# A change to a kernel

A Trainium2 kernel in raw Bass. Each change is traced through the code before it is run; then its result is given, and at the end why.

## The inputs

The reference program's inputs, by name, type and shape:

~~~text
x: float32 [6250, 256]
src: int32 [100000]
dst: int32 [100000]
edge_weight: float32 [100000]
L0_gnn_eps: float32 [1]
L0_gnn_W1: float32 [256, 256]
L0_gnn_b1: float32 [256]
L0_gnn_g1: float32 [256]
L0_gnn_be1: float32 [256]
L0_gnn_W2: float32 [256, 256]
L0_gnn_b2: float32 [256]
L0_gnn_g2: float32 [256]
L0_gnn_be2: float32 [256]
L0_ffn_Wr: float32 [256, 8]
L0_ffn_br: float32 [8]
L0_ffn_ln_g: float32 [8, 256]
L0_ffn_ln_b: float32 [8, 256]
L0_ffn_W1: float32 [8, 256, 1024]
L0_ffn_b1: float32 [8, 1024]
L0_ffn_W2: float32 [8, 1024, 256]
L0_ffn_b2: float32 [8, 256]
L1_gnn_c1_w1: float32 [256, 256]
L1_gnn_c1_b1: float32 [256]
L1_gnn_c1_w2: float32 [256, 256]
L1_gnn_c1_b2: float32 [256]
L1_gnn_c1_g: float32 [256]
L1_gnn_c1_b: float32 [256]
L1_gnn_bn1_g: float32 [256]
L1_gnn_bn1_b: float32 [256]
L1_gnn_c2_w1: float32 [256, 256]
L1_gnn_c2_b1: float32 [256]
L1_gnn_c2_w2: float32 [256, 256]
L1_gnn_c2_b2: float32 [256]
L1_gnn_c2_g: float32 [256]
L1_gnn_c2_b: float32 [256]
L1_gnn_bn2_g: float32 [256]
L1_gnn_bn2_b: float32 [256]
L1_ffn_sW1: float32 [256, 256]
L1_ffn_sb1: float32 [256]
L1_ffn_sW2: float32 [256, 128]
L1_ffn_sb2: float32 [128]
L1_ffn_sW3: float32 [128, 256]
L1_ffn_sb3: float32 [256]
L1_ffn_eW1: float32 [4, 256, 128]
L1_ffn_eb1: float32 [4, 128]
L1_ffn_eW2: float32 [4, 128, 64]
L1_ffn_eb2: float32 [4, 64]
L1_ffn_eW3: float32 [4, 64, 256]
L1_ffn_eb3: float32 [4, 256]
L1_ffn_gW: float32 [256, 4]
L1_ffn_gb: float32 [4]
~~~

## The kernel

This version passes the check below. Parts that the changes do not touch are left out, as marked.

~~~python
from contextlib import ExitStack
import numpy as np
import concourse.bass as bass
from concourse import mybir
F32 = mybir.dt.float32
I32 = mybir.dt.int32
I16 = mybir.dt.int16
BF16 = mybir.dt.bfloat16
ALU = mybir.AluOpType
ACT = mybir.ActivationFunctionType
AX = mybir.AxisListType
P = 128
N = 6250
D = 256
KD = D // P
NB = 50
FULL = N // P
REST = N - FULL * P
BLK = 2 * P
NJ = NB // 2
LAST = N - (NJ - 1) * BLK
EDGES = 100000
SRC, DST, WEIGHT = range(3)
EPT = 784
G = 4
NG = EPT // G
GE = G * P
GR = NG // 2
RING = 7
LEAD = 3
UN = 6
LR = RG = 3
COPIES = 3
MSG = LR * G * D
X_PART = 16
PROW = 6 * 2 * GE + 17 * D
SUM_ROWS = NB * P + P
ZERO = 17 * D
# ... lines 39 to 50 left out
def take(eng, sem, n=1):
    eng.wait_ge(sem, n)
    eng.sem_inc(sem, -n)
def chain(eng, ins, sem):
    ins.then_inc(sem, 1)
    take(eng, sem)
# ... lines 57 to 61 left out
        def sb(what, shape, dt=F32):
            return ctx.enter_context(nc.sbuf_tensor(f"{tag}_{what}", shape, dt))
        def sem(what):
            used.append(nc.alloc_semaphore(f"{tag}_{what}"))
            return used[-1]
# ... lines 67 to 70 left out
def flat(t):
    return t[:].rearrange("p a b -> p (a b)")
def carve(area, start, shape):
    size = int(np.prod(shape))
    v = area[:, start:start + size]
    if len(shape) == 2:
        v = v.rearrange("p (a b) -> p a b", b=shape[1])
    if len(shape) == 3:
        v = v.rearrange("p (a b c) -> p a b c", b=shape[1], c=shape[2])
    return v
# ... lines 81 to 83 left out
def prepare(nc, c, a):
    def run(block, sb, sem):
        af = flat(c.A)
# ... lines 87 to 91 left out
        at = 3 * size + ZERO
        turned = [af[0:GR, at + i * size:at + (i + 1) * size] for i in range(3)]
# ... lines 94 to 102 left out
        list_turned, list_copied = sem("list_turned"), sem("list_copied")
        range_ready, range_spread = sem("range_ready"), sem("range_spread")
        half_ready, half_out, zero_made, blank = sem("half_ready"), sem("half_out"), sem("zero_made"), sem("blank")
        def load_x(eng, lo, hi, part):
            eng.dma_start(c.X[:, lo:hi, :], a["x"][lo * P:hi * P, :].rearrange("(t p) d -> p t d", p=P)).then_inc(c.x_in[part], 16)
        @block.sync
        def _(sp):
            full = EDGES // GE
            even = (full - GR) // 16 * 16
            for i in order:
                sp.dma_start(raw[i][0:GR, 0:GE], a[names[i]][0:GR * GE].rearrange("(r e) -> r e", e=GE)).then_inc(edges_in[i], 16)
            for n, i in enumerate(order):
                e = a[names[i]]
                sp.wait_ge(pads, n + 1)
                sp.dma_start(raw[i][0:even, GE:2 * GE],
                             e[GR * GE:(GR + even) * GE].rearrange("(r e) -> r e", e=GE)).then_inc(edges_in[i], 16)
                sp.dma_start(raw[i][even:full - GR, GE:2 * GE],
                             e[(GR + even) * GE:full * GE].rearrange("(r e) -> r e", e=GE)).then_inc(edges_in[i], 16)
                sp.dma_start(raw[i][full - GR:full - GR + 1, GE:GE + EDGES % GE],
                             e[full * GE:EDGES].rearrange("(r e) -> r e", r=1)).then_inc(edges_in[i], 16)
            sp.dma_start(c.eps[:], a["L0_gnn_eps"][None, :].to_broadcast([P, 1])).then_inc(c.eps_in, 16)
# ... lines 124 to 136 left out
        @block.scalar
        def _(act):
            act.wait_ge(zero_made, 1)
# ... lines 140 to 148 stand in the diff
            pool.memset(c.upper[:], 1.0).then_inc(made, 1)
            pool.memset(c.ones[:], 1.0).then_inc(made, 1)
            pool.memset(zero[:], 0.0).then_inc(zero_made, 1)
# ... lines 152 to 154 left out
            pool.affine_select(out=c.ident[:], in_=c.ident[:], compare_op=ALU.not_equal, fill=1.0,
# ... lines 156 to 167 left out
            for lo, hi in ((0, 96), (96, REST)):
                pool.dma_start(c.X[lo:hi, FULL, :], a["x"][FULL * P + lo:FULL * P + hi, :]).then_inc(c.x_in[3], 16)
            pool.wait_ge(consts, 5)
        @block.tensor
        def _(pe):
            pe.wait_ge(consts, 1)
            for n, i in enumerate(order):
                pe.wait_ge(floats, n + 1)
                for h in range(2):
# ... lines 177 to 179 left out
                    mm.then_inc(list_turned, 1)
# ... lines 181 to 184 left out
        def _(dve):
            tt, ts = dve.tensor_tensor, dve.tensor_scalar
            dve.memset(raw[DST][:, GE:2 * GE], N - 1).then_inc(pads, 1)
            dve.memset(raw[SRC][:, GE:2 * GE], 0).then_inc(v, 1)
# ... lines 189 to 235 left out
            ts(other, row_of, -1.0, spare[:, 0:1], ALU.mult, ALU.add).then_inc(v, 1)
            dve.wait_ge(range_spread, 1)
            dve.tensor_copy(c.dst_ranges[:], c.ps[6][:, 0:NG * 2]).then_inc(v, 1)
            ts(first_node[:], first, float(P), None, ALU.mult).then_inc(v, 1)
# ... lines 240 to 242 left out
def load_w(eng, c, slot, w_dram):
    eng.dma_start(c.w[slot][:], w_dram.rearrange("(k p) n -> p k n", p=P)).then_inc(c.w_in[slot], 16)
def lanes_of(c, h):
    return flat(c.T)[:, MSG:MSG + LR * GE // 2].bitcast(I16).rearrange("p (h e) -> p h e", h=LR)[:, h % LR, :]
def load_lane(eng, c, g, h):
    eng.dma_start(lanes_of(c, h), c.src_dram[bass.ds(g * GE, GE)][None, :].to_broadcast([P, GE])).then_inc(c.lane_in[h], 16)
def scattered_sum(nc, c, a):
    LOOPS, TAIL = NG // UN, NG % UN
    NS = UN * G
    assert NS % COPIES == 0 and UN % 2 == 0 and UN % LR == 0
    def run(block, sb, sem):
        tf = flat(c.T)
        msg = carve(tf, 0, (LR * G, D))
        at = MSG + LR * GE // 2
# ... lines 257 to 263 left out
        goal, idx = sb("goal", [P, LR, G]), sb("idx", [P, LR, G], I32)
        rest = sb("rest", [P, G])
        out, mix = [c.ps[0:2], c.ps[2:4]], c.ps[4:7]
        rings = lambda name: [sem(f"{name}{h}") for h in range(LR)]
        three = lambda name: [sem(f"{name}{s}") for s in range(3)]
        v, small = sem("v"), sem("small")
# ... lines 270 to 272 left out
        fetched, out_free = pair(sem, "fetched"), pair(sem, "out_free")
        msg_ready, msg_free = rings("msg_ready"), rings("msg_free")
        added = [sem(f"added{n}") for n in range(NS)]
# ... lines 276 to 281 stand in the diff
            for t in tiles:
                act.activation(c.X[:, t, :], c.X[:, t, :], ACT.Identity, bias=minus_mean[:, t:t + 1]).then_inc(centred, 1)
        def tiles_of(eng, g):
            _, (lo, hi) = nc.values_load_multi_w_load_instructions(
                c.dst_ranges[0:1, bass.ds(g * 2, 2)], engines=[eng], min_val=0, max_val=FULL + 1,
                skip_runtime_bounds_check_because=CLAMPED)
# ... lines 288 to 297 stand in the diff
            for g in range((LOOPS - 1) * UN, NG):
                if g + 1 < NG:
                    ahead_of((g + 1) // UN, (g + 1) % UN)
                now(g // UN, g % UN)
        @block.sync
        def _(sp):
            def lane(i, h):
                take(sp, lane_free[h % LR])
# ... lines 306 to 310 left out
            with sp.Fori(1, LOOPS) as i:
                for h in range(UN):
                    lane(i, h)
            for h in range(TAIL):
                lane(LOOPS, h)
            sp.wait_ge(cols, 1)
            for lo, w, at in ((0, KD, 0), (KD * E8, KD, KD), (2 * KD * E8, KH, 2 * KD)):
                sp.dma_start(c.expert_dram[:, :, at:at + w].rearrange("e p w -> p e w"),
                             c.pcol[:, P + lo:P + lo + E8 * w].rearrange("p (e w) -> p e w", w=w)).then_inc(record_out, 16)
# ... lines 320 to 341 stand in the diff
            for h in range(TAIL):
                add_rows(LOOPS, h)
            for n in range(NS):
                pool.wait_ge(added[n], 16 * (LOOPS + (n < TAIL * G)))
        @block.scalar
        def _(act):
# ... lines 348 to 354 left out
            def ahead_of(i, h):
                lo, _ = tiles_of(mybir.EngineType.Activation, i * UN + h)
                scale_mix(lo, h % 2)
            def now(i, h):
                s, r = h % 2, h % LR
                lo, hi = tiles_of(mybir.EngineType.Activation, i * UN + h)
                with act.If(lo + 1 < hi):
                    with act.Fori(lo + 1, hi) as b:
                        scale_mix(within(b), 2)
                take(act, msg_free[r], G)
                take(act, goal_ready[r])
                act.copy(idx[:, r, :], goal[:, r, :])
                take(act, fetched[s])
                for q in range(2):
                    ins = act.activation(msg[:, r * G + q * 2:r * G + q * 2 + 2, :].rearrange("p j d -> p (j d)"), out[s][q][:], ACT.Copy)
                chain(act, ins, small)
# ... lines 371 to 376 stand in the diff
            centre(act, late_act)
            root(act, go, done, c.rstd)
            for s in range(3):
                act.sem_inc(coef_free[s], 1)
            for r in range(LR - 1):
                act.sem_inc(msg_free[r], G)
# ... lines 383 to 389 stand in the diff
                take(pe, pick_ready[s])
                take(pe, mix_free[s])
                for j in range(G):
                    mm = pe.matmul(mix[s][:, j * P:(j + 1) * P], picks[s][:, j, :], same[h % LR][:, j, :], start=True, stop=True)
# ... lines 394 to 400 left out
            def ahead_of(i, h):
                mix_picks(h, h % 2)
            def now(i, h):
                s = h % 2
                lo, hi = tiles_of(mybir.EngineType.PE, i * UN + h)
                take(pe, out_free[s])
                rows_of(lo, s, s, True)
                with pe.If(lo + 1 < hi):
                    with pe.Fori(lo + 1, hi) as b:
                        mix_picks(h, 2)
                        rows_of(within(b), s, 2, False)
                pe.matmul(out[s][1][0:32, 2 * D - 1:2 * D], c.blank[:], c.blank[:, 0:1], start=False, stop=True,
                          skip_group_check=True).then_inc(fetched[s], 1)
# ... lines 414 to 420 stand in the diff
            def lane_firsts(i, h):
                g, r = i * UN + h, h % LR
# ... lines 423 to 425 left out
                for j in range(G):
                    ins = dve.scalar_tensor_tensor(same[r][:, j, :], lane[:, j * P:(j + 1) * P], c.edges[:, SRC, bass.ds(g * G + j, 1)],
# ... lines 428 to 432 left out
                tt(goal[:, r, :], moved[:], c.row_of[:, bass.ds(g * G, G)], ALU.add).then_inc(goal_ready[r], 1)
            def pick(g, s, key):
                take(dve, pick_free[s])
                for j in range(G):
                    ins = ts(picks[s][:, j, :], c.iota[:], key(j), c.edges[:, WEIGHT, bass.ds(g * G + j, 1)], ALU.is_equal, ALU.mult)
                ins.then_inc(pick_ready[s], 1)
            def ahead_of(i, h):
                lane_firsts(i, h)
                g = i * UN + h
                pick(g, h % 2, lambda j: c.edges[:, DST, bass.ds(g * G + j, 1)])
            def now(i, h):
                g = i * UN + h
                lo, hi = tiles_of(mybir.EngineType.DVE, g)
                with dve.If(lo + 1 < hi):
                    with dve.Fori(lo + 1, hi) as b:
                        skip = nc.s_assert_within(b - lo, 1, FULL, skip_runtime_bounds_check_because=CLAMPED)
                        chain(dve, ts(rest[:], c.edges[:, DST, bass.ds(g * G, G)], c.first[:, bass.ds(skip, 1)], None, ALU.subtract), v)
                        pick(g, 2, lambda j: rest[:, j:j + 1])
# ... lines 451 to 466 left out
            def statistics():
                for part, n in ((0, X_PART // 4), (1, X_PART // 4), (2, (FULL - 2 * X_PART) // 4), (3, 2)):
                    dve.wait_ge(c.x_in[part], 16 * n)
                    if part == 1:
                        means(early, 0)
                means(late, 1)
                for t in late:
                    if t not in late_act:
                        ts(c.X[:, t, :], c.X[:, t, :], minus_mean[:, t:t + 1], None, ALU.add).then_inc(centred, 1)
                finish_stats(dve, go, done, c, v)
# ... lines 477 to 485 stand in the diff
def begin_stats(dve, act_go, c, v, at):
    st, mean, var, rstd = c.st[:, at], c.mean[:, at], c.var[:, at], c.rstd[:, at]
# ... lines 488 to 493 left out
    dve.tensor_scalar(rstd, var, EPS, None, ALU.add).then_inc(act_go, 1)
def finish_roots(dve, act_done, c, v, at):
    rstd = c.rstd[:, at]
# ... lines 497 to 499 left out
def finish_stats(dve, act_go, act_done, c, v, at=slice(0, NB)):
    begin_stats(dve, act_go, c, v, at)
    finish_roots(dve, act_done, c, v, at)
def norm_block(act, c, out, j):
    for q in range(2):
        t = j * 2 + q
        ins = act.activation(out[:, q, :], tile_at(c.X, t), ACT.Identity,
# ... lines 507 to 514 left out
def segment_sum(nc, c, edges, take_from, add_to, ranges, next_slot, next_w):
    def run(block, sb, sem):
        free = flat(c.A)
        msg = carve(free, 0, (RING * G, D))
        hot = carve(free, RING * G * D, (3, G, P))
        idx, edge = sb("idx", [P, RING, G], I32), sb("edge", [P, RING, 3, G])
# ... lines 521 to 543 left out
        def _(act):
# ... lines 545 to 548 left out
            def scale(q, h):
                act.wait_ge(landed[h], q * (16 * G) + 16 * G)
                for j in range(G):
                    m = msg[:, h * G + j, :]
                    ins = act.activation(m, m, ACT.Identity, scale=edge[:, h, WEIGHT, j:j + 1])
# ... lines 554 to 640 left out
def pair(sem, name):
    return [sem(f"{name}{s}") for s in range(2)]
# ... lines 643 to 645 left out
    at = c.pat[name][0] + skip
    return c.pcol[:, at:at + n]
def turn_to_cols(pe, c, row, turn):
    for s in range(2):
        for k in range(KD):
            mm = pe.transpose(turn[:, k * BLK + s * P:k * BLK + (s + 1) * P], row[:, s, k * P:(k + 1) * P], c.ident[:])
    return mm
def store_cols(act, c, j, src, bias):
    for m in range(KD):
        ins = act.activation(c.T[:, m, bass.ds(j * BLK, BLK)], src[:, m * BLK:(m + 1) * BLK], ACT.Identity,
                             bias=bias[:, m:m + 1])
    return ins
def apply_affine(act, c, out, src, func):
    for m in range(KD):
        ins = act.activation(out[:, m, :], src[:, m, :], func, bias=c.affine[:, 1, m:m + 1], scale=c.affine[:, 0, m:m + 1])
# ... lines 661 to 667 left out
def stats_blocks(dve, c, stats, stored):
    def one(j, n):
        take(dve, stored)
        for m in range(KD):
            ins = dve.bn_stats(stats[:, m, bass.ds(j, 1), :].rearrange("p a s -> p (a s)"), c.T[:, m, bass.ds(j * BLK, n)])
# ... lines 673 to 686 left out
def summed_product(nc, c, w, w_ready, bias, gamma, beta):
    CH = 2
    NC = -(-NJ // CH)
    RC = 4 if COPIES == 3 else 3
# ... lines 691 to 697 stand in the diff
        row_ready, row_free = pair(sem, "row_ready"), pair(sem, "row_free")
        part_in, part_free = ([sem(f"{n}{r}") for r in range(RC)] for n in ("part_in", "part_free"))
        turned, in_t, prod, out_free = pair(sem, "turned"), sem("in_t"), pair(sem, "prod"), pair(sem, "out_free")
        def part_of(j):
            return part[j // CH % RC][:, :, j % CH * 2 * D:(j % CH + 1) * 2 * D]
        @block.sync
        def _(sp):
            def load(n):
                tiles = min(2 * CH, NB - n * 2 * CH)
                for k in range(COPIES):
                    sp.dma_start(part[n % RC][:, k, 0:tiles * D],
                                 c.sum_dram[k][0:NB * P, :].rearrange("(p t) d -> p (t d)", t=NB)[:, n * 2 * CH * D:(n * 2 * CH + tiles) * D]
                                 ).then_inc(part_in[n % RC], 16)
            load(0)
            for n in range(1, NC):
                if n >= RC:
                    take(sp, part_free[n % RC])
                load(n)
        @block.scalar
        def _(act):
            def copy(j):
# ... lines 719 to 726 stand in the diff
                take(act, prod[s])
                chain(act, store_cols(act, c, j, out[s], bias), kept)
                act.sem_inc(out_free[s], 1)
                act.sem_inc(stored, 1)
            copy(0)
            for j in range(NJ):
                if j + 1 < NJ:
                    copy(j + 1)
                store(j)
            root_affine(act, c, go, done)
# ... lines 737 to 750 stand in the diff
                take(pe, out_free[s])
                product_cols(pe, w, cols_block(c, j), out[s]).then_inc(prod[s], 1)
# ... lines 753 to 756 left out
                    turn_sum(j + 1)
                product(j)
# ... lines 759 to 780 stand in the diff
                if j + 2 < NJ:
                    add_up(j + 2)
                if j >= 1:
                    stat(j - 1, BLK)
# ... lines 785 to 787 left out
def aggregate_product(nc, c, w, w_ready, bias, gamma, beta):
    def run(block, sb, sem):
# ... lines 790 to 792 left out
        prod, out_free = pair(sem, "prod"), pair(sem, "out_free")
# ... lines 794 to 819 left out
def norm_product(nc, c, w, w_ready, bias, gamma, beta):
    def run(block, sb, sem):
# ... lines 822 to 840 left out
        def _(dve):
            stat = stats_blocks(dve, c, stats, stored)
            def store(j, s, n=BLK):
                take(dve, prod[s])
                for m in range(KD):
                    ins = dve.tensor_scalar(c.T[:, m, bass.ds(j * BLK, BLK)], out[s][:, m * BLK:(m + 1) * BLK],
# ... lines 847 to 881 left out
        turn = c.ps[0:2]
        ready, free, turned, v = pair(sem, "ready"), pair(sem, "free"), pair(sem, "turned"), sem("v")
# ... lines 884 to 930 left out
        row = [sb(f"row{s}", [P, 2, D]) for s in range(2)]
        rows = c.A
        turn, out = c.ps[0:2], c.ps[2:4]
        w_in, v, go, done, kept, stored = (sem(n) for n in ("w_in", "v", "go", "done", "kept", "stored"))
        h_out, stats_ready, row_free = sem("h_out"), sem("stats_ready"), pair(sem, "row_free")
        row_ready, turned, col_ready, col_free = (pair(sem, n) for n in ("row_ready", "turned", "col_ready", "col_free"))
        prod, out_free, added = pair(sem, "prod"), pair(sem, "out_free"), sem("added")
# ... lines 938 to 983 left out
            def copy(s):
                take(dve, turned[s])
                take(dve, col_free[s])
                dve.sem_inc(row_free[s], 1)
                dve.tensor_copy(col[s][:], turn[s][:].rearrange("p (k n) -> p k n", k=KD)).then_inc(col_ready[s], 1)
# ... lines 989 to 1017 left out
        wr, br = sb("wr", [P, KD, ne]), sb("br", [P, ne])
        row = [sb(f"row{s}", [P, 2, D]) for s in range(2)]
# ... lines 1020 to 1022 left out
        logit, prob, eid, cand, pick1, pick2 = (carve(work, i * n3, (NB, ne)) for i in range(6))
        small = [carve(work, 6 * n3 + i * NB, (NB,)) for i in range(12)]
        top, total, p1, p2, first, q1, q2 = small[:7]
        tot, cum, cum2, pos = (carve(work, 3600 + i * n3, (NB, ne)) for i in range(4))
        turn, lg = c.ps[0:2], c.ps[2:4]
        w_in, v, go, done, mlp_in = (sem(n) for n in ("w_in", "v", "go", "done", "mlp_in"))
        row_ready, turned, col_ready, col_free, lg_ready = (pair(sem, n) for n in ("row_ready", "turned", "col_ready", "col_free", "lg_ready"))
# ... lines 1030 to 1035 left out
        idx = sb("idx", [P, NB, 2]) if moe else None
# ... lines 1037 to 1153 left out
            def copy(s):
                take(dve, turned[s])
                dve.sem_inc(row_free[s], 1)
                if not moe:
                    take(dve, col_free[s])
                chain(dve, dve.tensor_copy(col[s][:], turn[s][:].rearrange("p (k n) -> p k n", k=KD)), v)
                dve.sem_inc(col_ready[s], 1)
                if not moe:
                    dve.sem_inc(in_t, 1)
# ... lines 1163 to 1284 left out
        tf, af = flat(c.T), flat(c.A)
# ... lines 1286 to 1296 left out
        turn, ph, py = c.ps[0], c.ps[1:3], c.ps[3:5]
# ... lines 1298 to 1301 left out
        turned, xe_ready, h_ready, g_ready, y_read = (sem(n) for n in ("turned", "xe_ready", "h_ready", "g_ready", "y_read"))
# ... lines 1303 to 1428 left out
def combine_message(nc, c, w, w_ready, b_dram):
    PARTS = ((0, 6), (6, 16), (16, 26), (26, 38), (38, 50))
    WIDE = 12
    def run(block, sb, sem):
# ... lines 1433 to 1437 left out
        row = [sb(f"row{s}", [P, 2, D]) for s in range(2)]
        turn, out = c.ps[0:2], c.ps[2:4]
        b_in, v, go, done, stored, h_out = (sem(n) for n in ("b_in", "v", "go", "done", "stored", "h_out"))
        y_in, y_free, stats_ready = pair(sem, "y_in"), pair(sem, "y_free"), [sem(f"stats_ready{n}") for n in range(len(PARTS))]
        row_ready, turned, col_ready, row_free, col_free = (pair(sem, n) for n in ("row_ready", "turned", "col_ready", "row_free", "col_free"))
# ... lines 1443 to 1542 left out
        def _(dve):
# ... lines 1544 to 1547 left out
            for n, (lo, hi) in enumerate(PARTS):
                r = n % 2
                take(dve, y_in[r], 32)
                for k in range(2):
                    for t in range(lo, hi):
                        ins = dve.scalar_tensor_tensor(c.X[:, t, :], y[r][:, k, (t - lo) * D:(t - lo + 1) * D], c.pick[:, t, k:k + 1],
# ... lines 1554 to 1568 left out
def mlp_weights(c, a):
    af = flat(c.A)
# ... lines 1571 to 1580 left out
TAIL_PARTS = ((0, 4), (4, 9), (9, 15), (15, 23), (23, NJ))
# ... lines 1582 to 1589 left out
def last_rows_and_mlp(nc, c, a, out_dram):
    ne, W = EN, 2 * max(hi - lo for lo, hi in TAIL_PARTS)
    def run(block, sb, sem):
        af = flat(c.A)
        loads, (sw1, sw2, sw3, ew1, ew2, ew3) = mlp_weights(c, a)
        bias3 = [carve(af, 2816 + e * D, (D,)) for e in range(EN + 1)]
        lists = [sb(f"lists{s}", [ne, BLK])[:] for s in range(2)]
        h1, e1 = carve(af, 4096, (KD, BLK)), carve(af, 4608, (EN, BLK))
        h2, e2 = carve(af, 5632, (BLK,)), carve(af, 6144, (EP, BLK))
        sum_ = [carve(af, 7424 + s * 2 * D, (2, D)) for s in range(2)]
        row = [carve(af, 8448 + s * 2 * D, (2, D)) for s in range(2)]
        col = [carve(af, 9472 + s * KD * BLK, (KD, BLK)) for s in range(2)]
        logit = carve(af, 10496, (NB, ne))
        prob, cand, pick1, pick2, eid = (carve(af, 6656 + i * W * ne, (W, ne)) for i in range(5))
        small = [carve(af, 7000 + i * W, (W,)) for i in range(7)]
# ... lines 1605 to 1613 stand in the diff
        go, done, normed = sem("go"), sem("done"), sem("normed")
        row_ready, row_free = pair(sem, "row_ready"), pair(sem, "row_free")
        back, x_ready = pair(sem, "back"), pair(sem, "x_ready")
        lg_ready, list_ready, list_turned, list_read = (sem(n) for n in ("lg_ready", "list_ready", "list_turned", "list_read"))
# ... lines 1618 to 1624 left out
        last = len(TAIL_PARTS) - 1
        @block.sync
        def _(sp):
            sp.dma_start(wr[:], a["L1_ffn_gW"].rearrange("(k p) n -> p k n", p=P)).then_inc(w_in, 16)
            sp.dma_start(br[:], a["L1_ffn_gb"][None, :].to_broadcast([P, ne])).then_inc(w_in, 16)
            for view, source in loads:
                sp.dma_start(view, source).then_inc(mlp_in, 16)
            for e in range(EN):
                sp.dma_start(bias3[e], a["L1_ffn_eb3"][e:e + 1, :].to_broadcast([P, D])).then_inc(bias_in, 16)
            sp.dma_start(bias3[EN], a["L1_ffn_sb3"][None, :].to_broadcast([P, D])).then_inc(bias_in, 16)
            for j in range(NJ - 1):
                sp.wait_ge(stored, j + 1)
                sp.dma_start(out_dram[j * BLK:(j + 1) * BLK, :].rearrange("(t p) d -> p t d", p=P),
                             c.X[:, j * 2:j * 2 + 2, :]).then_inc(written, 16)
            sp.wait_ge(stored, NJ)
            for lo, hi in ((0, 96), (96, REST)):
                sp.dma_start(out_dram[FULL * P + lo:FULL * P + hi, :], c.X[lo:hi, FULL, :]).then_inc(written, 16)
# ... lines 1642 to 1645 left out
        def _(pool):
            pool.iota(eid, pattern=[[0, W], [1, ne]], base=0, channel_multiplier=0,
                      allow_small_or_imprecise_dtypes=True).then_inc(made, 1)
            def normalise(blocks):
                for b in blocks:
# ... lines 1651 to 1655 left out
                    for q in range(2):
                        t = b * 2 + q
                        ins = pool.tensor_scalar(row[b % 2][:, q, :], c.X[:, t, :], c.rstd[:, t:t + 1], c.shift[:, t:t + 1],
                                                 ALU.mult, ALU.add)
                    ins.then_inc(row_ready[b % 2], 1)
# ... lines 1661 to 1664 left out
                return [steps(at)[1] for at in POINTS if steps(at)[0] == "turn"]
# ... lines 1666 to 1676 left out
        def _(act):
            def rows_ahead(b):
                if b is None:
                    return
                s = b % 2
                if b >= 2:
                    take(act, sum_free[s])
                norm_block(act, c, sum_[s], b).then_inc(residual_ready[s], 1)
# ... lines 1685 to 1690 stand in the diff
                    act.sem_inc(row_free[b % 2], 1)
                    act.copy(cols_block(c, b), turn_at(b)[:].rearrange("p (k n) -> p k n", k=KD)).then_inc(x_ready[b % 2], 1)
                if kind == "logits":
                    take(act, lg_ready)
                    act.copy(lists[b % 2], lg_at(b)).then_inc(list_ready, 1)
            def part_root(p):
                lo, hi = TAIL_PARTS[p]
                root(act, go, done, c.rstd[:, lo * 2:hi * 2])
# ... lines 1699 to 1705 left out
            def upper():
# ... lines 1707 to 1710 left out
                for i in range(EN):
                    ins = act.activation(e1[:, i, :], up[1 + i // 2][:, i % 2 * BLK:(i % 2 + 1) * BLK], ACT.Relu, bias=e[:, i:i + 1])
                ins.then_inc(up_done, 1)
            def lower():
# ... lines 1715 to 1718 left out
                act.activation(h2, low[0][:, 0:BLK], ACT.Relu, bias=b).then_inc(low_done, 1)
            def spread_gates(j):
                for n, (lo, hi) in enumerate(TAIL_PARTS):
                    if lo == j:
                        act.wait_ge(gated, n + 1)
                act.copy(gate_rows.rearrange("p q (e h) -> p q e h", h=EH2),
                         c.gate[:, j * 2:j * 2 + 2, 0:ne][:, :, :, None].to_broadcast([P, 2, ne, EH2])).then_inc(gate_spread, 1)
# ... lines 1726 to 1744 stand in the diff
                for j in range(lo, hi):
                    i = j - lo
                    adds, steps = tail_slot(p, i)
                    ahead_adds, _ = tail_slot(p, i + 1) if j + 1 < hi else tail_slot(p + 1, 0)
                    topping = i == hi - lo - 1 and p < last
                    w = 2 * (TAIL_PARTS[p + 1][1] - TAIL_PARTS[p + 1][0]) if p < last else 0
# ... lines 1751 to 1755 left out
                    step(*steps("A"))
# ... lines 1757 to 1764 left out
                    step(*steps("D"))
# ... lines 1766 to 1768 left out
        def _(pe):
            def rows_back(b):
                if b is None:
                    return
                s = b % 2
                take(pe, cols_ready[s])
                take(pe, six_free)
                for q in range(2):
                    for k in range(KD):
                        mm = pe.transpose(six[:, q * D + k * P:q * D + (k + 1) * P], col[s][:, k, q * P:(q + 1) * P], c.ident[:])
                mm.then_inc(turned, 1)
            def step(kind, b):
                if kind == "turn":
                    take(pe, row_ready[b % 2])
                    if b > head:
                        take(pe, list_read)
                    turn_to_cols(pe, c, row[b % 2], turn_at(b)).then_inc(back[b % 2], 1)
                if kind == "logits":
                    take(pe, x_ready[b % 2])
                    for k in range(KD):
# ... lines 1789 to 1799 stand in the diff
                for m in range(KD):
                    for k in range(KD):
                        pe.matmul(up[0][:, m * BLK:(m + 1) * BLK], sw1[:, k, m * P:(m + 1) * P], x[:, k, :],
                                  start=(k == 0), stop=(k == KD - 1))
# ... lines 1804 to 1834 left out
                if q == 1:
                    mm.then_inc(res_ready, 1)
# ... lines 1837 to 1855 stand in the diff
                    adds, steps = tail_slot(p, j - lo)
                    if j + 1 < NJ:
                        upper_shared(j + 1)
                    gates_wide()
                    rows_back(adds("A"))
                    step(*steps("A"))
# ... lines 1862 to 1871 left out
                    step(*steps("D"))
        @block.vector
        def _(dve):
            tt = dve.tensor_tensor
            top, total, p1, p2, first, q1, q2 = small
            def rows_added(b):
                if b is None:
                    return
                s, x = b % 2, c.X[:, b * 2:b * 2 + 2, :]
                take(dve, residual_ready[s])
                take(dve, turned)
                dve.sem_inc(cols_free[s], 1)
                chain(dve, tt(sum_[s][:], sum_[s][:], six[:].rearrange("p (t d) -> p t d", t=2), ALU.add), v_dve)
                dve.sem_inc(six_free, 1)
                chain(dve, dve.scalar_tensor_tensor(x, sum_[s][:], 0.0, x, ALU.max, ALU.add), v_dve)
                dve.sem_inc(sum_free[s], 1)
                for q in range(2):
                    stat_tile(dve, c, b * 2 + q)
            def step(kind, b):
                if kind == "list":
                    take(dve, list_turned)
                    chain(dve, tt(logit[:, b * 2:b * 2 + 2, :], list_at(b).rearrange("p (t e) -> p t e", e=ne),
                                  br[:][:, None, :].to_broadcast([P, 2, ne]), ALU.add), v_dve)
                    dve.sem_inc(list_read, 1)
            def sums(p):
                lo, hi = TAIL_PARTS[p]
                dve.drain().then_inc(v_dve, 1)
                take(dve, v_dve)
                begin_stats(dve, go, c, v_dve, slice(lo * 2, hi * 2))
            def roots(p):
                lo, hi = TAIL_PARTS[p]
                finish_roots(dve, done, c, v_dve, slice(lo * 2, hi * 2))
                dve.sem_inc(normed, 1)
            def maxima(p):
                lo, hi = TAIL_PARTS[p]
                w = 2 * (hi - lo)
                here = logit[:, lo * 2:hi * 2, :]
                chain(dve, dve.tensor_reduce(top[:, 0:w], here, AX.X, ALU.max), v_dve)
                tt(prob[:, 0:w, :], here, bcast(top[:, 0:w], ne), ALU.subtract).then_inc(exp_go, 1)
            def choices(p):
# ... lines 1912 to 1926 left out
                tt(q1[:, 0:w], p1[:, 0:w], p1[:, 0:w], ALU.subtract).then_inc(v_dve, 1)
                tt(q2[:, 0:w], p2[:, 0:w], p1[:, 0:w], ALU.subtract).then_inc(v_dve, 1)
# ... lines 1929 to 1942 left out
            def gate_hidden():
# ... lines 1944 to 1946 left out
                tt(e, e, wide[:], ALU.mult).then_inc(e2_ready, 1)
            def result(j):
# ... lines 1949 to 1951 left out
                for e in range(ne):
                    for q in range(2):
                        dve.scalar_tensor_tensor(x[:, q, :], bias3[e], c.gate[:, j * 2 + q, e:e + 1], x[:, q, :],
                                                 ALU.mult, ALU.add).then_inc(v_dve, 1)
                    take(dve, v_dve, 2)
                take(dve, res_ready)
                chain(dve, tt(x, x, six[:].rearrange("p (t d) -> p t d", t=2), ALU.add), v_dve)
# ... lines 1959 to 1962 left out
            dve.wait_ge(made, 1)
            for b in range(*TAIL_PARTS[0]):
# ... lines 1965 to 1980 stand in the diff
                    adds, steps = tail_slot(p, i)
                    gate_hidden()
                    if i == hi - lo - 1 and p < last:
                        if p + 2 <= last:
                            roots(p + 2)
# ... lines 1986 to 1993 left out
                    step(*steps("D"))
# ... lines 1995 to 1999 left out
def build(nc, a, out_dram):
    c = Chip()
    c.pat = {}
    at = 0
    for name, rows in (("L0_gnn_b1", 2), ("L0_gnn_g1", 2), ("L0_gnn_be1", 2), ("L0_gnn_b2", 2), ("L0_gnn_g2", 2),
                       ("L0_gnn_be2", 2), ("L1_gnn_c1_b2", 2), ("L1_gnn_c1_g", 2), ("L1_gnn_c1_b", 2),
                       ("L1_gnn_bn1_g", 2), ("L1_gnn_bn1_b", 2), ("L1_gnn_c2_b2", 2), ("L1_gnn_c2_g", 2),
                       ("L1_gnn_c2_b", 2), ("L1_gnn_bn2_g", 2), ("L1_gnn_bn2_b", 2), ("L1_ffn_sb1", 2),
                       ("L1_ffn_sb2", 1), ("L1_ffn_eb1", 4), ("L1_ffn_eb2", 2)):
# ... lines 2009 to 2011 left out
    for name, at, rows in (("L0_ffn_ln_g", P, KD * E8), ("L0_ffn_ln_b", P + KD * E8, KD * E8),
                           ("L0_ffn_b1", P + 2 * KD * E8, KH * E8)):
# ... lines 2014 to 2017 left out
    c.sum_dram = [nc.dram_tensor(f"node_sums{k}", (SUM_ROWS, D), F32).ap() for k in range(COPIES)]
    c.src_dram = nc.dram_tensor("src_lanes", (NG * GE,), I16).ap()
    c.expert_dram = nc.dram_tensor("expert_cols", (E8, P, 2 * KD + KH), F32).ap()
    with ExitStack() as ctx:
        def sb(name, shape, dt=F32):
            return ctx.enter_context(nc.sbuf_tensor(name, shape, dt))
        c.X, c.A = sb("X", [P, NB, D]), sb("A", [P, NB, D])
# ... lines 2025 to 2027 left out
        c.ident, c.upper, c.ones = (sb(n, [P, P]) for n in ("ident", "upper", "ones"))
        c.node, c.mean, c.var, c.rstd, c.shift = (sb(n, [P, NB]) for n in ("node", "mean", "var", "rstd", "shift"))
        c.st = sb("st", [P, NB, 6])
        c.pcol, c.affine, c.eps = sb("pcol", [P, 2 * P]), sb("affine", [P, 2, KD]), sb("eps", [P, 1])
# ... lines 2032 to 2034 left out
        c.zeros = flat(c.A)[:, 6 * GE:6 * GE + ZERO]
# ... lines 2036 to 2039 left out
        c.blanked = [nc.alloc_semaphore(f"blanked{k}") for k in range(COPIES)]
# ... lines 2041 to 2045 left out
        c.ps = [ctx.enter_context(nc.psum_tensor(f"bank{i}", [P, 512], F32)) for i in range(8)]
# ... lines 2047 to 2076 left out
~~~

## The check

Each version is built for the chip and then run in the instruction-level simulator with its race detector on. The run must end, and the outputs must be finite and agree with the reference within bounds. A version can fail by a data race, a semaphore race, a deadlock, NaN or inf, wrong values, a read of memory that it has not written, or a refusal by the build. The simulator fills memory that was never written with NaN and refuses most reads of bytes that still belong to an earlier tile. The race detector takes semaphore waits and drains, with what follows from them, as order. Queue order serves between TensorE's matmuls and transposes, except in the row-tile case below; on another engine it does not order a compute instruction's write after an earlier compute instruction's read, whatever the distance. It also counts as data races, when nothing orders them, two engines on one PSUM bank and 32-partition quadrant, reads included; two matmuls from different row tiles of one tiling mode into one bank and quadrant; and two Pool instructions in which different Q7 cores both read or both write the same 16 partitions, the cores being counted from each operand's start partition. A wait on an engine's compute instruction covers its earlier compute instructions. Most reads of SBUF or PSUM bytes last written under another tensor's name are refused, padding included.

## Change 1, to the kernel above

~~~diff
--- before.py
+++ after.py
@@ -140,9 +140,10 @@
             act.copy(c.zeros, zero[:, 0:1].to_broadcast([P, ZERO])).then_inc(blank, 1)
             act.wait_ge(blank, 1)
             act.wait_ge(c.x_in[1], 16 * (X_PART // 4))
-            for k in range(COPIES):
+            for k in range(1, COPIES):
                 act.dma_start(c.sum_dram[k].rearrange("(p n r) d -> p n (r d)", p=P, r=ZERO // D),
                               c.zeros[:, None, :].to_broadcast([P, SUM_ROWS * D // P // ZERO, ZERO])).then_inc(c.blanked[k], 16)
+            act.dma_start(c.sum_dram[0][NB * P:SUM_ROWS, :], c.zeros[:, 0:D]).then_inc(c.blanked[0], 16)
         @block.gpsimd
         def _(pool):
             pool.memset(c.ident[:], 0.0).then_inc(made, 1)
@@ -276,6 +277,10 @@
         par_turned, cols, record_out = sem("par_turned"), sem("cols"), sem("record_out")
         scaled = sem("scaled")
         go, done, mean_ready, centred = sem("go"), sem("done"), pair(sem, "mean_ready"), sem("centred")
+        grown, begun, grown_ready = sb("grown", [P, NB]), sem("begun"), sem("grown_ready")
+        PART = 8
+        parts = [(lo, min(lo + PART, NB)) for lo in range(0, NB, PART)]
+        first_rows = [flat(c.A)[:, at:at + PART * D] for at in (6 * GE + ZERO, PROW + 2 * P)]
         early, late = range(0, FULL // 2), range(FULL // 2, NB)
         late_act = late[-10:]
         def centre(act, tiles):
@@ -288,10 +293,13 @@
             return nc.s_assert_within(lo, 0, FULL, skip_runtime_bounds_check_because=CLAMPED), hi
         def within(b):
             return nc.s_assert_within(b, 0, FULL, skip_runtime_bounds_check_because=CLAMPED)
-        def in_order(eng, ahead_of, now, between=lambda: None):
+        def in_order(eng, ahead_of, now, after=lambda n: None):
             ahead_of(0, 0)
-            between()
-            with eng.Fori(0, LOOPS - 1) as i:
+            for h in range(UN):
+                ahead_of((h + 1) // UN, (h + 1) % UN)
+                now(0, h)
+                after(h + 1)
+            with eng.Fori(1, LOOPS - 1) as i:
                 for h in range(UN):
                     ahead_of(i + (h + 1) // UN, (h + 1) % UN)
                     now(i, h)
@@ -320,22 +328,36 @@
             sp.wait_ge(record_out, 48)
         @block.gpsimd
         def _(pool):
+            def first_adds(h):
+                take(pool, msg_ready[h % LR])
+                for j in range(G):
+                    at, n = h * G + j, h * G + j - COPIES
+                    copy = 1 + at % (COPIES - 1)
+                    if at >= COPIES - 1:
+                        pool.wait_ge(added[at - COPIES + 1], 16)
+                    else:
+                        pool.wait_ge(c.blanked[copy], 16)
+                    pool.sem_inc(msg_free[n // G % LR], 1)
+                    pool.indirect_dma_start(c.sum_dram[copy],
+                                            bass.IndirectOffsetOnAxis(ap=idx[:, h % LR, j:j + 1], axis=0),
+                                            msg[:, h % LR * G + j, :], None, compute_op=ALU.add).then_inc(added[at], 16)
             def add_rows(i, h):
                 take(pool, msg_ready[h % LR])
                 for j in range(G):
                     at, n = h * G + j, h * G + j - COPIES
                     if n >= 0:
                         pool.wait_ge(added[n], i * 16 + 16)
-                    elif not isinstance(i, int) or i > 0:
+                    else:
                         pool.wait_ge(added[n + NS], i * 16)
-                    else:
-                        pool.wait_ge(c.blanked[at % COPIES], 16)
                     pool.sem_inc(msg_free[n // G % LR], 1)
                     pool.indirect_dma_start(c.sum_dram[at % COPIES],
                                             bass.IndirectOffsetOnAxis(ap=idx[:, h % LR, j:j + 1], axis=0),
                                             msg[:, h % LR * G + j, :], None, compute_op=ALU.add).then_inc(added[at], 16)
+            assert COPIES == 3 and NS % (COPIES - 1) == 0
             for h in range(UN):
-                add_rows(0, h)
+                first_adds(h)
+            pool.wait_ge(c.blanked[0], 16)
+            pool.wait_ge(begun, 16 * len(parts))
             with pool.Fori(1, LOOPS) as i:
                 for h in range(UN):
                     add_rows(i, h)
@@ -371,6 +393,16 @@
                 act.sem_inc(out_free[s], 1)
                 act.sem_inc(same_free[r], 1)
                 act.sem_inc(msg_ready[r], 1)
+            def first_sum(n):
+                lo, hi = parts[n]
+                rows = first_rows[n % 2]
+                if n >= 2:
+                    act.wait_ge(begun, 16 * (n - 1))
+                for t in range(lo, hi):
+                    ins = act.activation(rows[:, (t - lo) * D:(t - lo + 1) * D], c.X[:, t, :], ACT.Copy, scale=grown[:, t:t + 1])
+                chain(act, ins, small)
+                act.dma_start(c.sum_dram[0][0:NB * P, :].rearrange("(p t) d -> p (t d)", t=NB)[:, lo * D:hi * D],
+                              rows[:, 0:(hi - lo) * D]).then_inc(begun, 16)
             act.wait_ge(mean_ready[0], 1)
             centre(act, early)
             act.wait_ge(mean_ready[1], 1)
@@ -383,7 +415,11 @@
             if COPIES < G:
                 act.sem_inc(msg_free[LR - 1], G - COPIES)
             take(act, scaled)
-            in_order(act, ahead_of, now)
+            act.wait_ge(centred, NB)
+            act.wait_ge(c.blanked[COPIES - 1], 16)
+            act.wait_ge(grown_ready, 1)
+            first_sum(0)
+            in_order(act, ahead_of, now, lambda n: first_sum(n) if n < len(parts) else None)
         @block.tensor
         def _(pe):
             def mix_picks(h, s):
@@ -414,7 +450,8 @@
             pe.wait_ge(c.par_in, 16 * len(c.pat))
             for w in range(2):
                 pe.transpose(c.ps[7][:, w * P:w * P + P], c.prow[:, w, :], c.ident[:]).then_inc(par_turned, 1)
-            in_order(pe, ahead_of, now, lambda: pe.wait_ge(centred, NB))
+            pe.wait_ge(centred, NB)
+            in_order(pe, ahead_of, now)
         @block.vector
         def _(dve):
             tt, ts = dve.tensor_tensor, dve.tensor_scalar
@@ -477,9 +514,11 @@
                 dve.sem_inc(scaled, 1)
                 dve.wait_ge(c.eps_in, 16)
                 chain(dve, ts(c.eps[:], c.eps[:], 1.0, None, ALU.add), v)
+                ts(grown[:], c.rstd[:], c.eps[:, 0:1], None, ALU.mult).then_inc(grown_ready, 1)
                 dve.wait_ge(par_turned, 2)
                 dve.tensor_copy(c.pcol[:], c.ps[7][:, 0:2 * P]).then_inc(cols, 1)
-            in_order(dve, ahead_of, now, statistics)
+            statistics()
+            in_order(dve, ahead_of, now)
     stage(nc, run, "scattered_sum")
 def stat_tile(dve, c, t):
     return dve.bn_stats(c.st[:, bass.ds(t, 1), :].rearrange("p a s -> p (a s)"), tile_at(c.X, t))
@@ -691,7 +730,6 @@
     def run(block, sb, sem):
         row = [sb(f"row{s}", [P, 2, D]) for s in range(2)]
         stats, agg = sb("stats", [P, KD, NJ, 6]), sb("agg", [P, KD, 2])
-        grown = sb("grown", [P, NB])
         part = [carve(flat(c.A), r * COPIES * CH * BLK * KD, (COPIES, CH * BLK * KD)) for r in range(RC)]
         turn, out = c.ps[0:2], c.ps[2:4]
         v, go, done, kept, stored = (sem(n) for n in ("v", "go", "done", "kept", "stored"))
@@ -719,8 +757,6 @@
                 s = j % 2
                 take(act, turned[s])
                 act.sem_inc(row_free[s], 1)
-                if j % CH == CH - 1:
-                    act.sem_inc(part_free[j // CH % RC], 1)
                 act.copy(cols_block(c, j), turn[s][:].rearrange("p (k n) -> p k n", k=KD)).then_inc(in_t, 1)
             def store(j):
                 s = j % 2
@@ -737,14 +773,9 @@
         @block.tensor
         def _(pe):
             def turn_sum(j):
-                s, last = j % 2, part_of(j)[:, COPIES - 1, :]
+                s = j % 2
                 take(pe, row_ready[s])
-                for q in range(2):
-                    for k in range(KD):
-                        at = turn[s][:, k * BLK + q * P:k * BLK + (q + 1) * P]
-                        pe.matmul(at, row[s][:, q, k * P:(k + 1) * P], c.ident[:], start=True, stop=False)
-                        mm = pe.matmul(at, last[:, q * D + k * P:q * D + (k + 1) * P], c.ident[:], start=False, stop=True)
-                mm.then_inc(turned[s], 1)
+                turn_to_cols(pe, c, row[s], turn[s]).then_inc(turned[s], 1)
             def product(j):
                 s = j % 2
                 take(pe, in_t)
@@ -759,22 +790,20 @@
         @block.vector
         def _(dve):
             def add_up(j):
-                s, p = j % 2, part_of(j)
+                s, p, r = j % 2, part_of(j), j // CH % RC
                 if j % CH == 0:
-                    take(dve, part_in[j // CH % RC], 16 * COPIES)
+                    take(dve, part_in[r], 16 * COPIES)
                 for k in range(1, COPIES - 1):
                     chain(dve, dve.tensor_tensor(p[:, 0, :], p[:, 0, :], p[:, k, :], ALU.add), v)
                 take(dve, row_free[s])
-                for q in range(2):
-                    dve.scalar_tensor_tensor(row[s][:, q, :], c.X[:, j * 2 + q, :], grown[:, j * 2 + q:j * 2 + q + 1],
-                                             p[:, 0, q * D:(q + 1) * D], ALU.mult, ALU.add).then_inc(v, 1)
-                take(dve, v, 2)
+                chain(dve, dve.tensor_tensor(row[s][:].rearrange("p q d -> p (q d)"), p[:, 0, :], p[:, COPIES - 1, :], ALU.add), v)
+                if j % CH == CH - 1:
+                    dve.sem_inc(part_free[r], 1)
                 dve.sem_inc(row_ready[s], 1)
             stat = stats_blocks(dve, c, stats, stored)
             for s in range(2):
                 dve.sem_inc(row_free[s], 1)
                 dve.sem_inc(out_free[s], 1)
-            chain(dve, dve.tensor_scalar(grown[:], c.rstd[:], c.eps[:, 0:1], None, ALU.mult), v)
             add_up(0)
             add_up(1)
             for j in range(NJ):
@@ -1605,9 +1634,10 @@
         wr, br = sb("wr", [P, KD, ne]), sb("br", [P, ne])
         up, low, wide, six, seven = c.ps[0:3], c.ps[3:5], c.ps[5], c.ps[6], c.ps[7]
         head = TAIL_PARTS[0][1]
-        turn_at = lambda b: up[2] if b < head and b % 2 else seven
-        lg_at = lambda b: (up[0] if b < head else seven)[0:ne, 0:BLK]
-        list_at = lambda b: (up[1] if b < head else seven)[:, BLK:BLK + 2 * ne]
+        turn_at = lambda b: (seven, up[2], low[0], low[1])[b] if b < head else seven
+        lg_at = lambda b: (up[0], wide)[b // 2][0:ne, b % 2 * BLK:(b % 2 + 1) * BLK] if b < head else seven[0:ne, 0:BLK]
+        list_at = lambda b: up[1][:, b * 2 * ne:(b + 1) * 2 * ne] if b < head else seven[:, BLK:BLK + 2 * ne]
+        head_lists = carve(af, 10800, (head // 2, 2 * BLK))[0:ne]
         w_in, mlp_in, v, v_dve, made = (sem(n) for n in ("w_in", "mlp_in", "v", "v_dve", "made"))
         residual_ready, sum_free, cols_ready, cols_free = (pair(sem, n) for n in ("residual_ready", "sum_free", "cols_ready", "cols_free"))
         turned, six_free, res_ready = sem("turned"), sem("six_free"), sem("res_ready")
@@ -1685,6 +1715,7 @@
                 if b >= 2:
                     take(act, cols_free[s])
                 apply_affine(act, c, col[s], cols_block(c, b), ACT.Identity).then_inc(cols_ready[s], 1)
+            assert TAIL_PARTS[0] == (0, 4) and TAIL_PARTS[1] == (4, 9)
             def step(kind, b):
                 if kind == "turn":
                     take(act, back[b % 2])
@@ -1726,19 +1757,20 @@
             w0 = 2 * (TAIL_PARTS[0][1] - TAIL_PARTS[0][0])
             for b in range(*TAIL_PARTS[0]):
                 rows_ahead(b)
+            rows_ahead(head)
+            rows_ahead(head + 1)
             part_root(0)
             step("turn", 0)
-            for b in range(1, head + 1):
-                rows_ahead(TAIL_PARTS[1][0] + b - 1)
-                if b < head:
-                    step("turn", b)
-                step("logits", b - 1)
+            for b in range(1, head):
+                step("turn", b)
+                rows_ahead(head + 1 + b)
+            for n, bank in enumerate((up[0], wide)):
+                take(act, lg_ready, 2)
+                act.copy(head_lists[:, n, :], bank[0:ne, :]).then_inc(list_ready, 1)
+            part_root(1)
             first_exp(w0)
             upper()
             second_exp(w0)
-            for b in range(TAIL_PARTS[1][0] + head, TAIL_PARTS[1][1]):
-                rows_ahead(b)
-            part_root(1)
             spread_gates(0)
             rows_ahead(tail_slot(0, 0)[0]("A"))
             for p, (lo, hi) in enumerate(TAIL_PARTS):
@@ -1789,11 +1821,11 @@
                         mm = pe.matmul(lg_at(b), wr[:, k, :], cols_block(c, b)[:, k, :], start=(k == 0), stop=(k == KD - 1))
                     mm.then_inc(lg_ready, 1)
                 if kind == "list":
-                    take(pe, list_ready)
-                    if 0 < b < head:
-                        take(pe, list_read)
+                    if b >= head or b % 2 == 0:
+                        take(pe, list_ready)
+                    here = lists[b % 2] if b >= head else head_lists[:, b // 2, b % 2 * BLK:(b % 2 + 1) * BLK]
                     for q in range(2):
-                        mm = pe.transpose(list_at(b)[:, q * ne:(q + 1) * ne], lists[b % 2][:, q * P:(q + 1) * P], c.ident[0:ne, 0:ne])
+                        mm = pe.transpose(list_at(b)[:, q * ne:(q + 1) * ne], here[:, q * P:(q + 1) * P], c.ident[0:ne, 0:ne])
                     mm.then_inc(list_turned, 1)
             def upper_shared(j):
                 x = cols_block(c, j)
@@ -1837,19 +1869,25 @@
             pe.wait_ge(w_in, 32)
             for b in range(*TAIL_PARTS[0]):
                 rows_back(b)
+            rows_back(head)
             step("turn", 0)
-            for b in range(1, head + 1):
-                rows_back(TAIL_PARTS[1][0] + b - 1)
-                if b < head:
-                    step("turn", b)
-                step("logits", b - 1)
-                step("list", b - 1)
+            step("turn", 1)
+            rows_back(head + 1)
+            step("turn", 2)
+            rows_back(head + 2)
+            step("turn", 3)
+            step("logits", 0)
+            step("logits", 1)
+            rows_back(head + 3)
+            step("logits", 2)
+            step("logits", 3)
+            rows_back(head + 4)
+            for b in range(head):
+                step("list", b)
             pe.wait_ge(mlp_in, 16 * len(loads))
+            upper_shared(0)
             take(pe, list_read)
-            upper_shared(0)
             upper_experts(0)
-            for b in range(TAIL_PARTS[1][0] + head, TAIL_PARTS[1][1]):
-                rows_back(b)
             lower()
             for p, (lo, hi) in enumerate(TAIL_PARTS):
                 for j in range(lo, hi):
@@ -1965,16 +2003,17 @@
                 rows_added(b)
             sums(0)
             roots(0)
-            for b in range(1, head + 1):
-                rows_added(TAIL_PARTS[1][0] + b - 1)
-                step("list", b - 1)
+            for b in range(*TAIL_PARTS[1]):
+                rows_added(b)
+            sums(1)
+            take(dve, list_turned, head)
+            chain(dve, tt(logit[:, 0:2 * head, :], up[1][:, 0:2 * head * ne].rearrange("p (t e) -> p t e", e=ne),
+                          br[:][:, None, :].to_broadcast([P, 2 * head, ne]), ALU.add), v_dve)
+            dve.sem_inc(list_read, 1)
             maxima(0)
+            roots(1)
             choices(0)
             gates(0)
-            for b in range(TAIL_PARTS[1][0] + head, TAIL_PARTS[1][1]):
-                rows_added(b)
-            sums(1)
-            roots(1)
             for p, (lo, hi) in enumerate(TAIL_PARTS):
                 for j in range(lo, hi):
                     i = j - lo
~~~

### Trace

**Step 1. Hunks in order.**
- `prepare`: full blanking only for copies 1 and 2. Copy 0 gets zeros in its last 128 rows only.
- `scattered_sum` declarations: `grown`, `begun`, `grown_ready`, 7 `parts`, and two `first_rows` areas in `c.A`.
- `in_order`: group loop 0 is unrolled with a callback `after`. `between` goes.
- Pool: `first_adds` uses copies 1 and 2, then waits on `blanked[0]` and `begun`.
- ACT: `first_sum(n)` scales centred X into `first_rows[n % 2]` and sends it to copy 0 by DMA. New waits come before `in_order`.
- PE and DVE: the `centred` wait and `statistics()` move ahead of `ahead_of(0, 0)`. DVE makes `grown`.
- `summed_product`: `grown` goes, DVE does all the adding, `part_free` moves from ACT to DVE, and PE uses plain transposes.
- `last_rows_and_mlp`: new PSUM places for head blocks, `head_lists`, and a new order on ACT, PE and DVE.

**Step 2. Space and overlap of `first_rows`.** 6·GE + ZERO = 3072 + 4352 = 7424, so area 0 is 7424..9472. PROW + 256 = 10496 + 256 = 10752, so area 1 is 10752..12800, and `c.A` has 50·256 = 12800 columns. `c.zeros` is 3072..7424, so blanking DMAs still in flight are not touched. Area 0 overlaps `turned` of `prepare`, an earlier stage of the same tensor; the stage border is left out.

**Step 3. Is copy 0 fully defined before its first add?** The parts cover t = 0..49 in steps of 8 (the last is 48..50), and the view `"(p t) d -> p (t d)"` covers rows 0..6399. The blank covers 6400..6527. The row of X[p, t] is p·50 + t, the mapping the old sum used with `grown`. Pool waits `c.blanked[0]` for 16 and `begun` for 16·7 = 112, the full total. Closed.

**Step 4. Pool order on copies 1 and 2.** In loop 0, at = 0 uses copy 1 and at = 1 copy 2, each behind its `blanked`. At = 2 waits `added[0]`, which is the same copy. At = 3 releases message 0, and `added[0]` was waited one step earlier. At = 23 uses copy 2, at = 22 copy 1. In loop 1, at = 1 (copy 1) waits `added[22]` for 16 and at = 2 (copy 2) waits `added[23]`. At = 0 frees message 21 and waits `added[21]`. The last writers match. Closed by `pool.wait_ge(added[n + NS], i * 16)`.

**Step 5. Operands of `first_sum`.** `grown` comes from `c.rstd` and `c.eps` after a `chain` on DVE, whose wait covers earlier DVE work. ACT waits `grown_ready`. X is final after `act.wait_ge(centred, NB)`: 24 early and 26 late tiles make 50. A pointer scale is an ordinary ACTIVATE operand. `chain(act, ins, small)` puts the writes before the DMA. Sound so far.

**Step 6. Is the reuse of `first_rows` ordered?** The lines are `if n >= 2: act.wait_ge(begun, 16 * (n - 1))` and `.then_inc(begun, 16)`.
- n = 0: area 0 is filled and DMA 0 issued; nothing waits for it.
- n = 1, after group 0: area 1 is filled and DMA 1 issued, also without a wait on `begun`.
- n = 2, after group 1: area 0 is to be rewritten. The wait is `begun` ≥ 16, with DMA 0 and DMA 1 both possibly in flight and both adding to `begun`.

Could 16 be reached without DMA 0 complete? The Trainium skill's DMA page says that each of the engines posts its own +1, that completion is not FIFO per issuing engine, and that with two DMAs in flight on one semaphore a wait for 16·(k+1) can pass before DMA k has landed. Fifteen from DMA 0 and one from DMA 1 make 16, so this wait can be met by different increments.

Does another line order DMA 0 before n = 2? Between them ACT runs `now(0, 0)` and `now(0, 1)`, whose waits concern messages, goals and PSUM. Pool waits `begun` only after all of loop 0. Nothing printed closes it.

A middle trip is the same: n = 4 waits 48 while DMAs 2 and 3 may both be open, and area 0 belongs to DMA 2. The last, n = 6, waits 80 with DMAs 4 and 5 open.

The consequence is that ACT may overwrite rows that DMA n−2 still reads. The defect itself is in the semaphore.

**Step 7. Do other printed DMA waits share this shape?** `x_in` parts wait for their totals. `part_in` has one semaphore per ring slot and takes 16·COPIES. `added[n]` allows one DMA at a time, because the next loop's DMA waits behind it. `record_out` waits for 48, its total. `begun` in `first_sum` is the odd one.

**Step 8. Deadlock through the moved `statistics()`?** PE issues both `par_turned` transposes before its `centred` wait. ACT runs `centre` and `root` before `take(act, scaled)`. Neither needs a DVE pick. ACT's first `begun` wait is on DMAs already issued. Closed.

**Step 9. `summed_product`.** `row` = p0 + p1 + p2, with copy 0 already holding the grown X. PE no longer reads `part`, and `part_free` follows the chained add for odd j, once per part. Closed.

**Step 10. `last_rows_and_mlp`.**
- ACT `rows_ahead(4)` and `(5)` need `rows_added(2)` and `(3)`. `rows_ahead(6)` needs `rows_added(4)`, fed by PE `rows_back(4)`, which precedes turn 0. `rows_ahead(8)` needs `rows_added(6)`, fed by `rows_back(6)` before turn 3. No cycle.
- Banks: logits 0 and 1 share `up[0]`, 2 and 3 share `wide`, and each pair is read after `take(act, lg_ready, 2)`. Lists go to `up[1]`, which DVE reads after `take(dve, list_turned, head)`. `upper_shared(0)` writes `up[0]` after `list_ready`, and `upper_experts` follows `list_read`.
- `head_lists` is 10800..11824. `mlp_weights` is left out, so its places cannot be compared.

**Step 11. Forecast.** The one fault found is `begun`: two unordered DMAs in flight count into one semaphore, and the wait for 16·(n−1) can be met by either's increments. It arises early, in loop 0 of `scattered_sum`. The overwrite of `first_rows` is its consequence, so a semaphore race is ranked ahead of a data race. A pass would require the detector to accept same-queue DMA increments as ordered.

Verdict before the run: it fails with a semaphore race (chance of passing: 17 in 100).

### Result

The version failed with a semaphore race.

~~~text
SemaphoreRace: Activation (I-992) waits for semaphore $189 scattered_sum284_begun >= 16, which can be met by Activation (I-830) (incremented it to 16) and also by Activation (I-925) (incremented it to 32): on hardware the wait may pass after either.
~~~

## Trying a fix

Step 6 found it: I-992 is `first_sum(2)`'s wait on `$189` `begun` for 16, I-830 and I-925 the DMAs of parts 0 and 1. This repair counts each `first_rows` area separately; Pool's 112 becomes 64 and 48. No other printed wait shares the slip.

~~~diff
--- before.py
+++ after.py
@@ -278,5 +278,5 @@
         scaled = sem("scaled")
         go, done, mean_ready, centred = sem("go"), sem("done"), pair(sem, "mean_ready"), sem("centred")
-        grown, begun, grown_ready = sb("grown", [P, NB]), sem("begun"), sem("grown_ready")
+        grown, begun, grown_ready = sb("grown", [P, NB]), pair(sem, "begun"), sem("grown_ready")
         PART = 8
         parts = [(lo, min(lo + PART, NB)) for lo in range(0, NB, PART)]
@@ -358,5 +358,6 @@
                 first_adds(h)
             pool.wait_ge(c.blanked[0], 16)
-            pool.wait_ge(begun, 16 * len(parts))
+            for s in range(2):
+                pool.wait_ge(begun[s], 16 * len(parts[s::2]))
             with pool.Fori(1, LOOPS) as i:
                 for h in range(UN):
@@ -398,10 +399,10 @@
                 rows = first_rows[n % 2]
                 if n >= 2:
-                    act.wait_ge(begun, 16 * (n - 1))
+                    act.wait_ge(begun[n % 2], 16 * (n // 2))
                 for t in range(lo, hi):
                     ins = act.activation(rows[:, (t - lo) * D:(t - lo + 1) * D], c.X[:, t, :], ACT.Copy, scale=grown[:, t:t + 1])
                 chain(act, ins, small)
                 act.dma_start(c.sum_dram[0][0:NB * P, :].rearrange("(p t) d -> p (t d)", t=NB)[:, lo * D:hi * D],
-                              rows[:, 0:(hi - lo) * D]).then_inc(begun, 16)
+                              rows[:, 0:(hi - lo) * D]).then_inc(begun[n % 2], 16)
             act.wait_ge(mean_ready[0], 1)
             centre(act, early)
~~~

Each area now has at most one DMA in flight on its semaphore: part n waits for part n - 2 before rewriting the rows and adding again. Even parts end at 64, odd ones at 48, and Pool waits for both totals. One more semaphore is allocated, which likely fits. The larger risk is a fault hidden so far in the reordered tail, where `head_lists` lies beside places that left-out lines set. A pass is likelier than not. Chance of passing: 82 in 100.

The patched version passed the check.

The pass confirms that the race on `begun` is gone and that the second semaphore fits; the patched version was not run on a chip. The patch cures the fault: one DMA at most is open per semaphore, and parts 0 and 1 may still overlap. It gives up no part of the change, only one more semaphore. The reordered tail passed only together with the rest, so no run tested it alone.

## Why change 1 failed

The deciding rule is the message's and the Trainium skill's: its DMA page says that completion is not FIFO per issuing engine, and wants one semaphore per in-flight slot. Before the change these lines had nothing to protect: copy 0 was blanked like the others, and `summed_product` added the grown X, so there were no `first_rows` to reuse.

On a chip the wait can pass early, and ACT may overwrite rows that DMA 0 still reads. That page records stale data from this shape; for this kernel it is not run.

The trace in hindsight. Step 6 decided it, and step 11 rightly placed the semaphore race ahead of the overwrite. Step 9's "once per part" is loose: the last part holds only j = 24 and is never freed, which no later load needs. Two places rested on left-out lines: the `turned` overlap in step 2 needs `size`, which is not printed, and step 10 could not compare `head_lists` with `mlp_weights`. The patched version keeps both placements, so the check accepts them; that settles nothing about a chip. The same pass supports steps 3, 4, 8 and 9, whose lines the repair leaves as they are, apart from those on `begun`.

To carry over. When a change adds double-buffered DMAs that count into one semaphore, check at each reuse wait which DMAs can be in flight: a DMA that the wait does not count can help to meet it unless that DMA is ordered after the wait or after the DMAs that the wait counts. Where neither holds, as for DMA 1 here, give each slot its own semaphore.
